# A change to a kernel

A Trainium2 kernel in raw Bass. Each change is traced through the code before it is run; then its result is given, and at the end why.

## The inputs

From the reference program:

~~~python
kernel_name = 'mk_lm_tower_d1_tok_ids512_r4_daef56'
~~~

The reference program's inputs, by name, type and shape:

~~~text
x: int32 [16, 256]
fside_BS_position: float32 [16, 256]
L0_tok_embeddings: float32 [3072, 128]
L0_tok_centers: float32 [3072]
L0_tok_log_variances: float32 [3072]
L0_attn_W_DQ: float32 [128, 64]
L0_attn_W_UQ: float32 [64, 256]
L0_attn_W_QR: float32 [64, 256]
L0_attn_W_DKV: float32 [128, 128]
L0_attn_W_UK: float32 [128, 64]
L0_attn_W_UV: float32 [128, 128]
L0_attn_W_KR: float32 [128, 64]
L0_attn_W_VR: float32 [128, 512]
L0_attn_W_O: float32 [512, 128]
L0_attn_q_ln_w: float32 [64]
L0_attn_kv_ln_w: float32 [128]
L0_attn_q_head_norm_w: float32 [64]
L0_attn_k_head_norm_w: float32 [64]
L0_ffn_w1: float32 [64, 128, 256]
L0_ffn_b1: float32 [64, 256]
L0_ffn_w2: float32 [64, 256, 128]
L0_ffn_b2: float32 [64, 128]
L0_ffn_router_w: float32 [128, 64]
L0_ffn_router_b: float32 [64]
~~~

## The kernel

This version passes the check below. Parts that the changes do not touch are left out, as marked.

~~~python
from contextlib import ExitStack
from dataclasses import dataclass
import numpy as np
import concourse.bass as bass
from concourse import mybir
F32 = mybir.dt.float32
F32R = mybir.dt.float32r
I32 = mybir.dt.int32
ACT = mybir.ActivationFunctionType
ALU = mybir.AluOpType
AX = mybir.AxisListType
P = 128
# ... lines 13 to 22 left out
EXPERTS, HIDDEN, ACTIVE = 64, 256, 42
DROPPED = EXPERTS - ACTIVE
RMS_EPS = 1e-6
LN_EPS = 1e-5
MARK = -3.0e38
# ... lines 28 to 32 left out
WRING = 4
SPLIT_EARLY = 2
PARTS = 2
BLOCKS = 24
# ... lines 37 to 47 left out
LOW_AT, MIDDLE_AT, HIGH_AT = 34816, 53760, 135680
def after(eng, sem, value):
    if not isinstance(value, int) or value > 0:
        eng.wait_ge(sem, value)
# ... lines 52 to 74 left out
def in_range(t, n):
    return not isinstance(t, int) or 0 <= t < n
def lm_tower(nc, tok, pos, emb, centers, logvar, w_dq, w_uq, w_qr, w_dkv, w_uk, w_uv, w_kr, w_vr, w_o,
             q_ln, kv_ln, q_hn, k_hn, w1, b1, w2, b2_rev, router_rev, router_b_rev, rope_cos, rope_sin, out):
    comb_rows = nc.dram_tensor("comb_rows", [EXPERTS, TOKENS], F32, kind="Internal").ap()
    by_slot = nc.dram_tensor("by_slot", [ROWS, P], F32, kind="Internal").ap()
    mixed_rows = nc.dram_tensor("mixed_rows", [SPILL, DIM], F32, kind="Internal").ap()
    with ExitStack() as whole:
# ... lines 83 to 92 left out
        with ExitStack() as attention:
# ... lines 94 to 113 left out
            source = part("source", [P, TILES], I32)
# ... lines 115 to 117 left out
            with ExitStack() as tower:
# ... lines 119 to 124 left out
                spent, flag_of = embed_by_block(nc, tok, pos, centers, logvar, emb, e, ident, ones, ones_row, causal,
                                                npos, wsum, rsum, source, flag, by_slot, mixed, mixed_rows, stored,
                                                scattered, load_weights)
                embed_general(nc, e, h, ident, npos, wsum, rsum, source, mixed_rows, stored, flag_of, spent)
            with ExitStack() as mid:
# ... lines 130 to 142 left out
                low = Place(nc, LOW_AT)
                middle = Place(nc, MIDDLE_AT)
                high = Place(nc, HIGH_AT)
                f = expert_buffers(nc, mid, low, high)
                b1_t = low("b1_t", [P, HIDDEN // P, EXPERTS])
                x_hi = middle("x_hi", [P, TOKENS], F32R)
                x_lo = middle("x_lo", [P, TOKENS], F32R)
                comb_t = middle("comb_t", [EXPERTS, TOKENS])
# ... lines 151 to 157 left out
                last_heads = front(nc, block, mid, h, ident, ones, w, w_loaded, wsum, rsum, source, mixed_rows, stored,
# ... lines 159 to 165 left out
def load_attention(sp, w, loaded, w_dq, w_uq, w_qr, w_dkv, w_uk, w_uv, w_kr, w_vr, w_o, q_ln, kv_ln, q_hn, k_hn,
                   rope_cos, rope_sin):
    def load(to, source):
        sp.dma_start(to, source).then_inc(loaded, 16)
# ... lines 170 to 196 left out
    assert len(issued) == LOADS_OF_ATTENTION
def embed_buffers(nc, ctx):
    def sb(name, shape):
        return ctx.enter_context(nc.sbuf_tensor(name, shape, F32))
# ... lines 201 to 205 left out
def embed_by_block(nc, tok, pos, centers, logvar, emb, e, ident, ones, ones_row, causal, npos, wsum, rsum, source, flag,
                   by_slot, mixed, mixed_rows, stored, scattered, load_weights):
    QUADS = TILES // QUAD
    LOADS = SLOT_TILES // QUAD
    table = e["table"]
    with ExitStack() as ctx:
        def sb(name, shape, dt=F32):
            return ctx.enter_context(nc.sbuf_tensor("b_" + name, shape, dt))
        def sem(name):
            handle = ctx.enter_context(nc.semaphore("b_" + name))
            numbers.append(handle.num)
            return handle
# ... lines 218 to 245 left out
        left = sb("left", [P, QUAD, P])
# ... lines 247 to 258 left out
        ps_b = ctx.enter_context(nc.psum_tensor("b_ps_b", [P, 512], F32))
# ... lines 260 to 328 left out
        def _(pool):
# ... lines 330 to 341 left out
            pool.affine_select(out=earlier[:], in_=ones[:], compare_op=ALU.is_gt, fill=0.0, base=0,
                               pattern=[[1, P]], channel_multiplier=-1).then_inc(masks, 1)
            pool.affine_select(out=goes_on[:], in_=ones[:, 0:1].unsqueeze(2).broadcast_to([P, BLOCKS, TILES]),
                               compare_op=ALU.is_gt, fill=0.0, base=0, pattern=[[0, BLOCKS], [1, TILES]],
# ... lines 346 to 385 left out
        def _(dve):
# ... lines 387 to 398 left out
            dve.scalar_tensor_tensor(out=abs_rows[:], in0=tok_f[:], scalar=CHR_JUMP, in1=pos_rows[:],
                                     op0=ALU.mult, op1=ALU.add).then_inc(abs_ready, 1)
            dve.wait_ge(blocks_in, 32)
            dve.tensor_reduce(edges[:, 0:1], blocks[:, 0, :], AX.X, ALU.min)
            mark(dve.tensor_reduce(edges[:, 1:2], blocks[:, 0, :], AX.X, ALU.max))
# ... lines 404 to 414 left out
            dve.tensor_reduce(counts[:], own[:], AX.X, ALU.add).then_inc(counted, 1)
            dve.wait_ge(masks, 3)
            link(dve.tensor_tensor_scan(rank[:].rearrange("p b t -> p (b t)"),
                                        goes_on[:].rearrange("p b t -> p (b t)"),
                                        own[:].rearrange("p b t -> p (b t)"), 0.0, ALU.mult, ALU.add))
            find_block(range(QUADS // 2, QUADS))
            dve.wait_ge(based, 1)
            link(dve.tensor_tensor(rank[:], rank[:], over_tiles(ps_b[:, 0:BLOCKS]), ALU.add))
            link(dve.tensor_tensor(rank[:], rank[:], own[:], ALU.mult))
            link(dve.tensor_reduce(place[:], rank[:].rearrange("p b t -> p t b"), AX.X, ALU.add))
            dve.tensor_scalar(known[:], place[:], 1.0, None, ALU.is_ge)
            link(dve.scalar_tensor_tensor(out=slot[:], in0=tokpos[:, 0, :], scalar=float(SLOTS), in1=place[:],
                                          op0=ALU.mult, op1=ALU.add))
            dve.scalar_tensor_tensor(out=held[:], in0=place[:], scalar=float(SLOTS), in1=known[:], op0=ALU.is_le,
                                     op1=ALU.mult)
            link(dve.scalar_tensor_tensor(out=slot[:], in0=slot[:], scalar=-1.0, in1=spill[:], op0=ALU.add,
                                          op1=ALU.subtract))
            link(dve.tensor_tensor(slot[:], slot[:], held[:], ALU.mult))
            link(dve.tensor_tensor(slot[:], slot[:], spill[:], ALU.add))
            dve.tensor_copy(dest[:], slot[:])
            dve.tensor_scalar(source[:], slot[:], float(SPILL - 1), None, ALU.min).then_inc(dest_ready, 1)
            for q in range(QUADS):
# ... lines 437 to 448 left out
                for k in tiles:
                    last = dve.match_replace(left[:, k, :], top_a[:, k, :], z[:, b, k, :], MARK)
                link(last)
                for k in tiles:
                    last = dve.max(top_b[:, q * QUAD + k, :], left[:, k, :])
# ... lines 454 to 462 left out
            link(dve.tensor_reduce(edges[:, 2:3], blocks[:, 1, :], AX.X, ALU.max))
# ... lines 464 to 469 left out
            low, high, weakest = (over_tiles(ps_b[:, edges_at][:, k * BLOCKS:(k + 1) * BLOCKS]) for k in range(3))
            position = over_blocks(tokpos[:, 1, :])
            dve.tensor_tensor(far[:], low, position, ALU.subtract)
# ... lines 473 to 476 left out
            link(dve.scalar_tensor_tensor(out=far[:], in0=own[:], scalar=MASKED, in1=far[:], op0=ALU.mult, op1=ALU.add))
            link(dve.tensor_reduce(nearest[:], far[:].rearrange("p b t -> p t b"), AX.X, ALU.max))
# ... lines 479 to 482 left out
            dve.tensor_reduce(doubts[:], doubt[:], AX.X, ALU.max).then_inc(doubts_ready, 1)
            dve.wait_ge(chosen, TILES)
            link(dve.reciprocal(rsum[:], wsum[:]))
# ... lines 486 to 544 left out
    assert numbers == list(range(numbers[0], numbers[-1] + 1))
    return range(numbers[0], numbers[-1] + 1), flag_of
def embed_general(nc, e, h, ident, npos, wsum_out, rsum_out, source, mixed_rows, stored, flag_of, spent):
# ... lines 548 to 550 left out
    with ExitStack() as ctx:
        def sb(name, shape, dt=F32):
            return ctx.enter_context(nc.sbuf_tensor("g_" + name, shape, dt))
        def sem(name):
            return ctx.enter_context(nc.semaphore("g_" + name))
# ... lines 556 to 584 left out
        def _(act):
            def square(t, r):
                if in_range(t, TILES):
                    after(act, chosen, t - (RING - 1))
# ... lines 589 to 593 left out
            def copy_out(t, k):
                if in_range(t, TILES):
                    act.wait_ge(turned, t * PARTS + (k + 1))
                    after(act, product, (t - 1) * PARTS + (k + 1))
# ... lines 598 to 613 left out
        def _(pool):
# ... lines 615 to 617 left out
            def body(pool):
                pool.iota(source[:], pattern=[[P, TILES]], base=0, channel_multiplier=1)
# ... lines 620 to 624 left out
        def _(dve):
            def select(t, r):
# ... lines 627 to 629 left out
                link(dve.match_replace(z[:, r, :], top_a[:], z[:, r, :], MARK))
                link(dve.max(top_b[:], z[:, r, :]))
                link(dve.memset(top_b[:, TOPK - 8:8], MARK))
                link(dve.match_replace(z[:, r, :], top_b[:], z[:, r, :], MARK))
                dve.scalar_tensor_tensor(out=gauss[:, r, :], in0=z[:, r, :], scalar=MARK, in1=gauss[:, r, :],
# ... lines 635 to 637 left out
            def step(t, r):
# ... lines 639 to 641 left out
                if in_range(done, TILES):
                    link = chained(dve, fin_step, done)
                    link(dve.reciprocal(rsum[:, ro:ro + 1], wsum[:, ro:ro + 1]))
# ... lines 645 to 659 left out
        def _(pe):
            def turn(t, r, k):
                if in_range(t, TILES):
                    pe.wait_ge(chosen, t + 1)
                    after(pe, copied, (t - 1) * PARTS + (k + 1))
# ... lines 665 to 668 left out
            def multiply(t, b, k):
                if in_range(t, TILES):
                    if k == 0:
                        after(pe, tile_done, t - 1)
# ... lines 673 to 685 left out
def front(nc, block, signals, h, ident, ones, w, w_loaded, wsum, rsum, source, mixed_rows, stored, rows_back, qk, v_all,
          rms, rms_ready, res_added, tile_copied):
    QUADS = TILES // QUAD
# ... lines 689 to 698 left out
    with ExitStack() as ctx:
        def sb(name, shape, dt=F32):
            return ctx.enter_context(nc.sbuf_tensor("p_" + name, shape, dt))
        def sem(name):
            return signals.enter_context(nc.semaphore("p_" + name))
# ... lines 704 to 762 left out
        def square(act, n):
            if in_range(n, TILES):
                act.wait_ge(roped, n + 2)
                after(act, head_sums, n - 2)
# ... lines 767 to 771 left out
        def sum_up(dve, n):
            if in_range(n, TILES):
                dve.wait_ge(squared, n + 2)
                dve.tensor_reduce(hs[:, n // QUAD % 2, both_in_quad(n), :], sq[:, n % 4:n % 4 + 2], AX.X, ALU.add
                                  ).then_inc(head_sums, 2)
        def head_means(dve, q):
            if in_range(q, QUADS):
                b = q % 2
                dve.wait_ge(head_sums, (q + 1) * QUAD)
                dve.scalar_tensor_tensor(out=hs[:, b, :, 0:HEADS], in0=hs[:, b, :, 0:HEADS], scalar=1.0 / HD,
                                         in1=eps_q[:, b].unsqueeze(2).broadcast_to([P, QUAD, HEADS]),
                                         op0=ALU.mult, op1=ALU.add)
                dve.tensor_scalar(hs[:, b, :, HEADS:NH], hs[:, b, :, HEADS:NH], 1.0 / HD, RMS_EPS, ALU.mult,
                                  ALU.add).then_inc(hs_ready, 1)
        def head_rms(dve, q):
            if in_range(q, QUADS):
                dve.wait_ge(h_rooted, q + 1)
                dve.reciprocal(rms[:, q * QUAD:(q + 1) * QUAD, :], h_root[:]).then_inc(rms_ready, 1)
        @block.gpsimd
        def _(pool):
            for k in range(HRING):
                pool.wait_ge(stored[k], 16 * STORES_OF)
            for t in range(TILES):
                if t % QUAD == 0 and t // QUAD >= AHEAD:
                    pool.wait_ge(x_normed, t // QUAD - AHEAD + 1)
                pool.indirect_dma_start(h[:, t, :], None, mixed_rows,
                                        bass.IndirectOffsetOnAxis(ap=source[:, t:t + 1], axis=0)
                                        ).then_inc(rows_back[t // QUAD], 16)
        @block.scalar
        def _(act):
# ... lines 802 to 805 left out
            def norm_x(q):
                if in_range(q, QUADS):
                    act.wait_ge(ln_ready, q + 1)
                    after(act, x_turned, q)
# ... lines 810 to 817 left out
            def copy_c(q):
                if in_range(q, QUADS):
                    act.wait_ge(c_ready, q + 1)
                    after(act, ss_ready, q)
# ... lines 822 to 864 left out
        def _(dve):
            mark, settle, link = chain(dve, dve_step, 0)
            def statistics(q):
                if in_range(q, QUADS):
# ... lines 869 to 876 left out
                    dve.tensor_tensor(var_eps[:, b], mean_var[:, b, :, 1], eps_w[:, at], ALU.add
                                      ).then_inc(var_ready, 1)
            def deviations(q):
                if in_range(q, QUADS):
                    b = q % 2
                    dve.wait_ge(x_rooted, q + 1)
                    link(dve.reciprocal(rstd[:, b], x_root[:, b]))
                    dve.scalar_tensor_tensor(out=shift[:, b], in0=mean_var[:, b, :, 0], scalar=-1.0, in1=rstd[:, b],
                                             op0=ALU.mult, op1=ALU.mult).then_inc(ln_ready, 1)
            def latent_means(q):
                if in_range(q, QUADS):
                    after(dve, hs_ready, q - 1)
                    dve.wait_ge(ss_ready, q + 1)
                    dve.tensor_scalar(eps_q[:, q % 2], ps_cqs[:, SS_Q:SS_Q + QUAD], RMS_EPS / LQ, RMS_EPS * RMS_EPS,
                                      ALU.mult, ALU.add)
                    dve.tensor_scalar(kv_mean[:], ps_cqs[:, SS_KV:SS_KV + QUAD], 1.0 / LKV, RMS_EPS, ALU.mult, ALU.add
                                      ).then_inc(kv_mean_ready, 1)
            def latent_rms(q):
                if in_range(q, QUADS):
                    dve.wait_ge(kv_rooted, q + 1)
                    dve.reciprocal(kv_rms[:, q % 2], kv_root[:]).then_inc(kv_ready, 1)
            def residual(n):
                if in_range(n, TILES):
                    t = tile_of(n)
                    dve.wait_ge(products, n + 1)
                    dve.scalar_tensor_tensor(out=h[:, t, :], in0=h[:, t, :], scalar=rsum[:, t:t + 1],
                                             in1=ps_rkv[:, n % SLOTS_OF, RES_AT], op0=ALU.mult, op1=ALU.add
                                             ).then_inc(res_added, 1)
            def rotate(n):
                if in_range(n, TILES):
# ... lines 907 to 910 left out
                    after(dve, roped, n)
# ... lines 912 to 917 left out
                    dve.tensor_tensor(pair[:, :, :, DN:HD], turned_cos[:], turned_sin[:], ALU.add).then_inc(roped, 2)
# ... lines 919 to 933 left out
            deviations(0)
            statistics(1)
            deviations(1)
            latent_means(0)
            statistics(2)
            deviations(2)
            latent_rms(0)
            for s in range(1, QUADS + 1):
# ... lines 942 to 952 left out
                deviations(s + 2)
# ... lines 954 to 958 left out
        def _(pe):
# ... lines 960 to 969 left out
            def turn_x(q):
                if in_range(q, QUADS):
                    pe.wait_ge(x_normed, q + 1)
                    after(pe, c_copied, q)
# ... lines 974 to 976 left out
            def latents(q):
                if in_range(q, QUADS):
                    pe.wait_ge(x_copied, q + 1)
                    after(pe, kv_mean_ready, q)
# ... lines 981 to 994 left out
            def pair(n):
                if in_range(n, TILES):
# ... lines 997 to 1000 left out
                    after(pe, tile_copied, n + 2 - SLOTS_OF)
# ... lines 1002 to 1013 left out
            turn_x(0)
            for s in range(QUADS + 1):
# ... lines 1016 to 1020 left out
                turn_x(s + 1)
# ... lines 1022 to 1029 left out
def attend(nc, block, signals, h, ident, causal, w_out, k_scale, qk, v_all, rms, rms_ready, res_added, tile_copied, qkn, v_s, q_t,
# ... lines 1031 to 1033 left out
    with ExitStack() as ctx:
        def sb(name, shape, dt=F32):
            return ctx.enter_context(nc.sbuf_tensor(name, shape, dt))
        def sem(name):
            return signals.enter_context(nc.semaphore(name))
# ... lines 1039 to 1049 left out
        router = make_router(banks_s[0:2], banks_s[2:4], banks_p)
# ... lines 1051 to 1140 left out
        def _(pool):
            def norm_qk(u, r):
                if in_range(u, UNITS):
                    after(pool, q_turned, u - 1)
# ... lines 1145 to 1147 left out
            def copy_v(u, r):
                if in_range(u, UNITS):
                    q, s = r % 2, r // 2 % 2
                    after(pool, mixed, u - 2 - q)
# ... lines 1152 to 1161 left out
                copy_v(u - 3, (r - 3) % 4)
                norm_p(u - 3, (r - 3) % 4)
            pool.wait_ge(rms_ready, 1)
            norm_qk(0, 0)
            norm_qk(1, 1)
            all_steps(pool, step)
        @block.vector
        def _(dve):
            def copy_q(u, r):
                if in_range(u, UNITS):
                    dve.wait_ge(q_turned, u + 1)
                    dve.tensor_copy(q_t[:, r % 2], ps_qy[:]).then_inc(q_copied, 1)
            def copy_o(u):
                if in_range(u, UNITS):
                    dve.wait_ge(mixed, u + 1)
                    dve.tensor_copy(o_t[:], ps_ko[:]).then_inc(o_copied, 1)
            def add_y(u):
                if in_range(u, UNITS):
                    dve.wait_ge(y_ready, u + 1)
                    dve.tensor_tensor(h[:, u, :], h[:, u, :], ps_qy[:, 0, :], ALU.add).then_inc(y_added, 1)
            def copy_far(u, r):
                if in_range(u, UNITS) and r % 2:
                    dve.wait_ge(scored, u + 1)
                    dve.tensor_copy(sm[:, r, :, 0:P], ps_s[:, :, 0:P])
            def mask(u, r):
                if in_range(u, UNITS):
                    q = r % 2
                    dve.wait_ge(scored, u + 1)
                    if q:
                        after(dve, p_turned, blocks_before(u - 4, r) + q + 1)
                    dve.tensor_tensor(sm[:, r, :, q * P:(q + 1) * P], ps_s[:, :, q * P:(q + 1) * P],
                                      causal[:].unsqueeze(1).broadcast_to([P, HEADS, P]), ALU.add
                                      ).then_inc(masked, 1)
            def maximum(u, r):
                if in_range(u, UNITS):
                    dve.wait_ge(masked, u + 1)
                    dve.tensor_reduce(neg_max[:, r, :], sm[:, r, :, 0:(r % 2 + 1) * P], AX.X, ALU.max, negate=True
                                      ).then_inc(max_ready, 1)
            def invert(u, r):
                if in_range(u, UNITS):
                    dve.wait_ge(exp_done, u + 1)
                    dve.reciprocal(rinv[:, r, :], rowsum[:, r, :]).then_inc(rinv_ready, 1)
            def statistics(u, slot):
                if in_range(u, UNITS):
                    hold(dve, y_added, u + 1)
                    if not isinstance(u, int) or u > 0:
                        hold(dve, mv_ready, u)
                    dve.bn_stats(stats[:], h[:, u, :]).then_inc(stats_ready, 1)
                    if slot == 0:
                        after(dve, mv_copied, u // 4)
                    hold(dve, stats_ready, u + 1)
                    dve.bn_aggr(mv_ring[:, slot, :], stats[:]).then_inc(mv_ready, 1)
            def step(u, r):
                copy_o(u - 5)
                if isinstance(u, int) and u == UNITS + 3:
                    router.maximum(dve, 0)
                    router.probabilities(dve, 0)
                copy_q(u, r)
                maximum(u - 1, (r - 1) % 4)
                copy_far(u, r)
                mask(u, r)
                invert(u - 2, (r - 2) % 4)
                add_y(u - 5)
                statistics(u - 5, (r - 5) % 4)
                if isinstance(u, int) and u == 0:
                    last_head_sums(dve)
                if isinstance(u, int) and u == 1:
                    last_head_rms(dve)
                if isinstance(u, int) and u == UNITS + 1:
                    dve.wait_ge(mv_copied, UNITS // 4 - 1)
                    router.shifted_of(dve, 0)
                    router.deviations(dve, 0)
                if isinstance(u, int) and u == UNITS + 3:
                    router.choose(dve, 0)
                    router.maximum(dve, 1)
            all_steps(dve, step)
        @block.tensor
        def _(pe):
            def project_out(u):
                if in_range(u, UNITS):
                    pe.wait_ge(o_copied, u + 1)
                    for j in range(GROUP):
                        last = pe.matmul(ps_qy[:, 0, :], o_t[:, j, :], w_out[:, j, :], start=(j == 0),
                                         stop=(j == GROUP - 1))
                    last.then_inc(y_ready, 1)
            def turn_p(u, r, k):
                if in_range(u, UNITS):
                    if k == 0:
                        pe.wait_ge(p_normed, u + 1)
                    after(pe, p_copied, blocks_before(u, r) + k)
                    for n in range(HEADS):
                        last = pe.transpose(ps_p[:, n, :], sm[:, r, n, k * P:(k + 1) * P], ident[:])
                    last.then_inc(p_turned, 1)
            def turn_q(u, r):
                if in_range(u, UNITS):
                    after(pe, y_added, u - 5)
                    after(pe, q_copied, u)
                    for j in range(GROUP):
                        last = pe.transpose(ps_qy[:, j, :], qkn[:, r % 2, KV * j:KV * (j + 1), :]
                                            .rearrange("p n d -> p (n d)"), ident[:])
                    last.then_inc(q_turned, 1)
            def turn_k(u, r):
                if in_range(u, UNITS):
                    pe.wait_ge(qk_normed, u + 1)
                    after(pe, o_copied, u - 5)
                    after(pe, k_copied, u)
                    pe.transpose(ps_ko[:, 0, :], qkn[:, r % 2, HEADS:NH, :].rearrange("p n d -> p (n d)"), ident[:]
                                 ).then_inc(k_turned, 1)
            def mix(u, r):
                if in_range(u, UNITS):
                    q, s = r % 2, r // 2 % 2
                    if in_range(u + 5, UNITS):
                        pe.wait_ge(k_copied, u + 6)
                    else:
                        pe.wait_ge(o_copied, u)
                    pe.wait_ge(v_ready, u + 1)
                    pe.wait_ge(p_copied, blocks_before(u, r) + q + 1)
                    for k in range(q + 1):
                        for g in range(KV):
                            at = slice(g * HD, (g + 1) * HD)
                            last = pe.matmul(ps_ko[at, :, :].rearrange("p j q -> p (j q)"), v_s[:, s, k, at],
                                             p_t[:, k, g * GROUP:(g + 1) * GROUP, :].rearrange("p j q -> p (j q)"),
                                             start=(k == 0), stop=(k == q))
                    last.then_inc(mixed, 1)
            def score(u, r):
                if in_range(u, UNITS):
                    q, s = r % 2, r // 2 % 2
                    pe.wait_ge(q_copied, u + 1)
                    pe.wait_ge(k_copied, u + 1)
                    after(pe, masked, u)
                    for n in (n for pair in range(GROUP) for n in (pair, pair + GROUP)):
                        at = slice(n // GROUP * HD, (n // GROUP + 1) * HD)
                        last = pe.matmul(ps_s[:, n, 0:(q + 1) * P], q_t[at, q, n % GROUP, :],
                                         k_t[at, s, 0:(q + 1) * P], start=True, stop=True)
                    last.then_inc(scored, 1)
            def step(u, r):
                v = u - 4
                turn_p(v, r, 0)
                turn_k(u + 1, (r + 1) % 4)
                score(u, r)
                if r % 2:
                    turn_p(v, r, 1)
                project_out(u - 5)
                if isinstance(u, int) and u in (UNITS + 2, UNITS + 3):
                    pe.wait_ge(masked, UNITS)
                    router.turn_x(pe, u - (UNITS + 2))
                mix(v, r)
                if isinstance(u, int) and u in (UNITS + 2, UNITS + 3):
                    router.logit(pe, u - (UNITS + 2))
                turn_q(u + 1, (r + 1) % 4)
            turn_k(0, 0)
            turn_q(0, 0)
            pe.wait_ge(res_added, TILES)
            pe.wait_ge(tile_copied, TILES)
            all_steps(pe, step)
        return router, qk_normed, y_ready, mv_copied
class Place:
    def __init__(self, nc, at):
        self.nc, self.at = nc, at
    def __call__(self, name, shape, dt=F32):
        size = 4
        for n in shape[1:]:
            size = size * n
        handle = self.nc.alloc_sbuf_tensor_at(name, shape, dt, offset=self.at)
        self.at = self.at + (size + 31) // 32 * 32
        return handle
@dataclass
class Routing:
    load_router: object
    root: object
    norm: object
    warm_exp: object
    copy_x: object
    first_exps: object
    second_exps: object
    weigh: object
    copy_comb: object
    low_x: object
    shifted_of: object
    deviations: object
# ... lines 1342 to 1347 stand in the diff
    turn_b1: object
    turn_comb: object
    hi_ready: object
    x_used: object
    exp_one: object
    b1_copied: object
    comb_copied: object
def routing(nc, signals, sb, ps_x, ps_l, ps_c, h, ident, ones_row, router_rev, router_b_rev, mv, rstd, x_hi, x_lo,
            comb_t, f, b1_t):
# ... lines 1357 to 1362 stand in the diff
    rw = sb("rw", [P, EXPERTS])
    rb = sb("rb", [1, EXPERTS])
    shifted = sb("r_shifted", [P, TILES])
    root_of = sb("r_root", [P, TILES])
    shift = sb("r_shift", [P, TILES])
    warm = sb("r_warm", [P, 1])
    xn = sb("r_xn", [P, 2, QT, DIM])
    x_s = sb("x_s", [P, 2, GT])
    neg_max = sb("r_neg_max", [P, 2, QT])
    e1 = sb("e1", [P, 2, QT, EXPERTS])
    s1 = sb("s1", [P, 2, QT])
    neg_s1 = sb("neg_s1", [P, QT])
    neg_r1 = sb("neg_r1", [P, 2, QT])
# ... lines 1376 to 1382 stand in the diff
    r2 = sb("r2", [P, 2, QT])
    loads = sem("r_loads")
    var_eps = sem("r_var_eps")
    rooted = sem("r_rooted")
    ln_step = sem("r_ln_step")
    ln_ready = sem("r_ln_ready")
    normed = sem("r_normed")
    turned = sem("r_turned")
    x_copied = sem("r_x_copied")
    hi_ready = sem("hi_ready")
    x_used = sem("x_used")
    logits = sem("logits")
# ... lines 1395 to 1400 stand in the diff
    r2_ready = sem("r2_ready")
    comb_ready = sem("comb_ready")
    comb_turned = sem("comb_turned")
    comb_copied = sem("comb_copied")
    b1_turned = sem("b1_turned")
    b1_copied = sem("b1_copied")
    def cols(q):
        return slice(q * GT, (q + 1) * GT)
    def spread(of_tile):
        return of_tile.unsqueeze(2).broadcast_to([P, QT, EXPERTS])
    def load_router(sp):
        sp.dma_start(rw[:], router_rev).then_inc(loads, 16)
        sp.dma_start(rb[:], router_b_rev.rearrange("(a n) -> a n", a=1)).then_inc(loads, 16)
    def root(act, part):
        act.wait_ge(var_eps, part + 1)
        act.activation(root_of[:, PART_TILES[part]], shifted[:, PART_TILES[part]], ACT.Sqrt).then_inc(rooted, 1)
    def norm(act, q):
        if in_range(q, QUADS):
            act.wait_ge(ln_ready, 2 if q == QUADS - 1 else 1)
            after(act, turned, q - 1)
            for k in range(QT):
                t = q * QT + k
                last = act.activation(xn[:, q % 2, k, :], h[:, t, :], ACT.Identity, scale=rstd[:, t:t + 1],
                                      bias=shift[:, t:t + 1])
            last.then_inc(normed, 1)
    def warm_exp(act):
        act.activation(warm[:], root_of[:, 0:1], ACT.Exp, scale=0.0)
    def copy_x(act, q):
        if in_range(q, QUADS):
            b = q % 2
            act.wait_ge(turned, q + 1)
            after(act, x_used, q - 1)
            act.activation(x_s[:, b], ps_x[b], ACT.Copy).then_inc(x_copied, 1)
            act.activation(x_hi[:, cols(q)], ps_x[b], ACT.Copy).then_inc(hi_ready, 1)
    def first_exps(act, q):
        if in_range(q, QUADS):
            b = q % 2
            act.wait_ge(max_ready, q + 1)
            for k in range(QT):
                last = act.activation(e1[:, b, k, :], ps_l[b][:, k * EXPERTS:(k + 1) * EXPERTS], ACT.Exp,
                                      bias=neg_max[:, b, k:k + 1], accum_out=s1[:, b, k:k + 1])
            last.then_inc(exp_one, 1)
    def second_exps(act, q):
        if in_range(q, QUADS):
            b = q % 2
            act.wait_ge(p_ready, q + 1)
            for k in range(QT):
                last = act.activation(e2[:, b, k, :], neg_p[:, b, k, :], ACT.Exp, scale=-1.0,
                                      bias=neg_r1[:, b, k:k + 1])
            last.then_inc(exp_two, 1)
    def weigh(act, q):
        if in_range(q, QUADS):
            b = q % 2
            act.wait_ge(r2_ready, q + 1)
            after(act, comb_turned, q - 1)
            for k in range(QT):
                last = act.activation(comb[:, b, k, :], top[:, b, k, :], ACT.Copy, scale=r2[:, b, k:k + 1])
            last.then_inc(comb_ready, 1)
    def copy_comb(act, q):
        if in_range(q, QUADS):
            act.wait_ge(comb_turned, q + 1)
            act.activation(comb_t[:, cols(q)], ps_c[q % 2][0:EXPERTS], ACT.Copy).then_inc(comb_copied, 1)
    def low_x(pool, q):
        pool.wait_ge(hi_ready, q + 1)
        pool.tensor_tensor(x_lo[:, cols(q)], x_s[:, q % 2], x_hi[:, cols(q)].bitcast(F32), ALU.subtract
                           ).then_inc(x_used, 1)
    def shifted_of(dve, part):
        at = PART_TILES[part]
        dve.tensor_scalar(shifted[:, at], mv[:, at, 1], LN_EPS, None, ALU.add).then_inc(var_eps, 1)
    def deviations(dve, part):
        at = PART_TILES[part]
        dve.wait_ge(rooted, part + 1)
        dve.reciprocal(rstd[:, at], root_of[:, at]).then_inc(ln_step, 1)
        dve.wait_ge(ln_step, part + 1)
        dve.scalar_tensor_tensor(out=shift[:, at], in0=mv[:, at, 0], scalar=-1.0, in1=rstd[:, at], op0=ALU.mult,
                                 op1=ALU.mult).then_inc(ln_ready, 1)
    def maximum(dve, q):
        if in_range(q, QUADS):
            b = q % 2
            dve.wait_ge(logits, q + 1)
            dve.tensor_reduce(neg_max[:, b], ps_l[b][:, 0:QT * EXPERTS].rearrange("p (k e) -> p k e", k=QT),
                              AX.X, ALU.max, negate=True).then_inc(max_ready, 1)
    def probabilities(dve, q):
        if in_range(q, QUADS):
            b = q % 2
# ... lines 1486 to 1505 stand in the diff
                if op == "marks":
                    last = dve.memset(low[:, tiles.start:tiles.stop, DROPPED - taken:8], MARK)
                for k in tiles:
# ... lines 1509 to 1524 stand in the diff
                        ).then_inc(b1_copied, 1)
    def turn_x(pe, q):
        if in_range(q, QUADS):
            pe.wait_ge(normed, q + 1)
            after(pe, hi_ready, q - 1)
            for k in range(QT):
                last = pe.transpose(ps_x[q % 2][:, k * P:(k + 1) * P], xn[:, q % 2, k, :], ident[:])
            last.then_inc(turned, 1)
    def logit(pe, q):
        if in_range(q, QUADS):
            b = q % 2
            pe.wait_ge(loads, 32)
            after(pe, exp_one, q - 1)
            pe.matmul(ps_l[b][:, 0:QT * EXPERTS], ones_row[:],
                      rb[:].unsqueeze(1).broadcast_to([1, QT, EXPERTS]), start=True, stop=False)
            pe.wait_ge(x_copied, q + 1)
            for k in range(QT):
                last = pe.matmul(ps_l[b][:, k * EXPERTS:(k + 1) * EXPERTS], x_s[:, b, k * P:(k + 1) * P], rw[:],
                                 start=False, stop=(k == QT - 1))
            last.then_inc(logits, 1)
    def turn_b1(pe):
        pe.wait_ge(f["b1_in"], 16)
        for c in range(HC):
            last = pe.transpose(ps_c[1][:, c * EXPERTS:(c + 1) * EXPERTS], f["b1_rows"][:, c * P:(c + 1) * P],
                                ident[0:EXPERTS, 0:EXPERTS])
        last.then_inc(b1_turned, 1)
    def turn_comb(pe, q):
        if in_range(q, QUADS):
            after(pe, comb_copied, q - 1)
            pe.wait_ge(comb_ready, q + 1)
            for k in range(QT):
# ... lines 1556 to 1562 stand in the diff
    @block.sync
    def _(sp):
        def write_rows(q):
            at = slice(q * GT, (q + 1) * GT)
            sp.wait_ge(router.comb_copied, q + 1)
            sp.dma_start(comb_rows[:, at], comb_t[:, at]).then_inc(f["rows_out"], 16)
        sp.wait_ge(qk_normed, TILES)
        router.load_router(sp)
        loader.biases(sp)
        sp.wait_ge(y_ready, TILES)
        for r in range(WRING):
            loader.weights(sp, r, r)
        for q in range(GROUPS):
            write_rows(q)
        sp.wait_ge(f["rows_out"], 16 * GROUPS)
        for r in range(WRING):
            loader.row(sp, 0, r, r)
        for q in range(GROUPS, QUADS):
            write_rows(q)
    @block.scalar
    def _(act):
        for s in range(1, QUADS):
            router.first_exps(act, s + 1)
            router.copy_x(act, s + 2)
            router.weigh(act, s - 1)
            router.norm(act, s + 3)
            router.copy_comb(act, s - 2)
            router.second_exps(act, s + 1)
            if s == 1:
                router.root(act, 1)
# ... lines 1593 to 1608 stand in the diff
                dve.wait_ge(mv_copied, TILES // 4)
# ... lines 1610 to 1615 stand in the diff
        for s in range(QUADS):
            router.turn_x(pe, s + 2)
            router.logit(pe, s + 2)
            if s == 2:
                pe.wait_ge(router.b1_copied, 1)
            router.turn_comb(pe, s - 1)
def expert_buffers(nc, ctx, low, high):
    def sem(name):
        return ctx.enter_context(nc.semaphore(name))
    return {
        "w_raw": low("w_raw", [P, WRING, 2, HIDDEN]),
        "w_hi": low("w_hi", [P, WRING, 2, HIDDEN], F32R),
        "w_lo": high("w_lo", [P, WRING, 2, HIDDEN], F32R),
        "c_row": high("c_row", [P, WRING, SWEEP_TOKENS]),
        "b1_rows": low("b1_rows", [EXPERTS, HIDDEN]),
        "b2_rows": low("b2_rows", [EXPERTS, DIM]),
        "b1_in": sem("b1_in"),
        "b2_in": sem("b2_in"),
        "w_in": [sem(f"w_in{k}") for k in range(WRING)],
        "row_in": [sem(f"row_in{k}") for k in range(WRING)],
        "rows_out": sem("rows_out"),
        "hi_copied": sem("hi_copied"),
        "w_split": sem("w_split"),
    }
class ExpertLoads:
    def __init__(self, f, comb_rows, w1, b1, w2, b2_rev):
        self.f, self.comb_rows, self.w1, self.b1, self.w2, self.b2_rev = f, comb_rows, w1, b1, w2, b2_rev
    def biases(self, sp):
        sp.dma_start(self.f["b1_rows"][:], self.b1).then_inc(self.f["b1_in"], 16)
        sp.dma_start(self.f["b2_rows"][:], self.b2_rev).then_inc(self.f["b2_in"], 16)
    def weights(self, sp, e, r):
        w_raw, w_in = self.f["w_raw"], self.f["w_in"][r]
        sp.dma_start(w_raw[:, r, 0, :], self.w1[e]).then_inc(w_in, 16)
        sp.dma_start(w_raw[:, r, 1, :].rearrange("p (c n) -> p c n", n=DIM),
                     self.w2[e].rearrange("(c p) n -> p c n", p=P)).then_inc(w_in, 16)
    def row(self, sp, w, e, r):
        row = self.comb_rows[bass.ds(EXPERTS - 1 - e, 1), bass.ds(w * SWEEP_TOKENS, SWEEP_TOKENS)]
        sp.dma_start(self.f["c_row"][:, r, :], row.broadcast_to([P, SWEEP_TOKENS])).then_inc(self.f["row_in"][r], 16)
def split_weights(pool, f, e, r, loaded, free=None):
    w_raw, w_hi, w_lo = f["w_raw"], f["w_hi"], f["w_lo"]
    pool.wait_ge(f["w_in"][r], loaded)
    if free is not None:
        free()
    pool.tensor_copy(w_hi[:, r], w_raw[:, r]).then_inc(f["hi_copied"], 1)
    pool.wait_ge(f["hi_copied"], e + 1)
    pool.tensor_tensor(w_lo[:, r], w_raw[:, r], w_hi[:, r].bitcast(F32), ALU.subtract).then_inc(f["w_split"], 1)
def experts(nc, block, signals, middle, high, h, ident, x_hi, x_lo, comb_t, f, loader, b1_t, act_out, scaled, router,
            out):
    LAG = 4
    RING = LAG
    STEPS = GROUPS * EXPERTS
    BODY = GROUPS * WRING
    ROUNDS = EXPERTS // WRING
    HC = HIDDEN // P
    GTILES = GT // P
    with ExitStack() as ctx:
        def sem(name):
            return signals.enter_context(nc.semaphore(name))
        w_hi, w_lo, c_row, b2_rows, b2_in, row_in, w_split = (
            f[k] for k in ("w_hi", "w_lo", "c_row", "b2_rows", "b2_in", "row_in", "w_split"))
        s_hi = middle("s_hi", [P, RING, HC, GT], F32R)
        s_lo = middle("s_lo", [P, RING, HC, GT], F32R)
        y_t = high("y_t", [P, GROUPS, GT])
        warm = high("f_warm", [P, 1])
        ps_h = ctx.enter_context(nc.psum_tensor("f_ps_h", [P, 2, HC, GT], F32))
        ps_y = ctx.enter_context(nc.psum_tensor("f_ps_y", [P, GROUPS, GT], F32))
        hidden = sem("hidden")
        gelu_done = sem("gelu_done")
        scaled_ready = sem("scaled_ready")
# ... lines 1685 to 1696 left out
        def _(sp):
            def load(w, e, r):
                hold(sp, w_split, w * EXPERTS + e - (WRING - 1))
                loader.weights(sp, e, r)
                hold(sp, scaled_ready, (w * EXPERTS + e) * GROUPS - (WRING - 1) * GROUPS)
# ... lines 1702 to 1708 left out
            with sp.Fori(1, ROUNDS) as i:
# ... lines 1710 to 1712 left out
            for w in range(1, SWEEPS):
                with sp.Fori(0, ROUNDS) as i:
# ... lines 1715 to 1720 left out
        def _(pool):
# ... lines 1722 to 1727 left out
            with pool.Fori(1, SWEEPS * ROUNDS) as i:
# ... lines 1729 to 1768 left out
        def _(dve):
# ... lines 1770 to 1779 left out
            def low(S, r):
# ... lines 1781 to 1783 left out
            def add_y(w, g):
                dve.wait_ge(y_turned, w * GROUPS + (g + 1))
                tiles = slice(w * (GROUPS * GTILES) + g * GTILES, w * (GROUPS * GTILES) + (g + 1) * GTILES)
                dve.tensor_tensor(h[:, tiles, :], h[:, tiles, :], ps_y[:, g, :].rearrange("p (t d) -> p t d", d=DIM),
                                  ALU.add).then_inc(y_added, 1)
            for w in range(SWEEPS):
                start = w * STEPS
                rows = w * (16 * ROUNDS)
                for r in range(BODY):
# ... lines 1793 to 1795 left out
                    if w or r:
                        low(start + (r - 1), (r - 1) % BODY)
                with dve.Fori(1, STEPS // BODY) as i:
                    for r in range(BODY):
                        scale(start + i * BODY + r, rows + i * 16 + 16, r, True)
                        low(start + i * BODY + (r - 1), (r - 1) % BODY)
            low(SWEEPS * STEPS - 1, BODY - 1)
# ... lines 1803 to 1805 left out
        def _(pe):
# ... lines 1807 to 1843 left out
            for w in range(SWEEPS):
                start = w * STEPS
                for r in range(BODY):
                    if LAG <= r < LAG + GROUPS:
                        after(pe, y_added, (w - 1) * GROUPS + (r - LAG + 1))
# ... lines 1849 to 1854 left out
                    if w == 0 and r == LAG - 1:
                        router.turn_comb(pe, LAST)
                    first(start + r, w * EXPERTS + r // GROUPS, w, r, w > 0 or r >= 2)
# ... lines 1858 to 1861 left out
                with pe.Fori(1, STEPS // BODY) as i:
                    for r in range(BODY):
                        at = start + i * BODY
                        second(at + (r - LAG), (r - LAG) % BODY, False, False)
                        first(at + r, w * EXPERTS + i * WRING + r // GROUPS, w, r, True)
# ... lines 1867 to 1907 left out
~~~

## The check

Each version is built for the chip and then run in the instruction-level simulator with its race detector on. The run must end, and the outputs must be finite and agree with the reference within bounds. A version can fail by a data race, a semaphore race, a deadlock, NaN or inf, wrong values, a read of memory that it has not written, or a refusal by the build. The simulator fills memory that was never written with NaN and refuses most reads of bytes that still belong to an earlier tile.

## Change 1, to the kernel above

~~~diff
--- before.py
+++ after.py
@@ -1342,6 +1342,9 @@
     maximum: object
     probabilities: object
     choose: object
+    negate: object
+    keep_top: object
+    sum_top: object
     copy_b1: object
     turn_x: object
     logit: object
@@ -1357,6 +1360,7 @@
     QT = GT // P
     QUADS = TILES // QT
     HC = HIDDEN // P
+    ROUNDS = 7
     PART_TILES = (slice(0, TILES - QT), slice(TILES - QT, TILES))
     def sem(name):
         return signals.enter_context(nc.semaphore(name))
@@ -1376,7 +1380,7 @@
     neg_p = sb("neg_p", [P, 2, QT, EXPERTS])
     comb = sb("comb", [P, 2, QT, EXPERTS])
     e2 = sb("e2", [P, 2, QT, EXPERTS])
-    left = sb("left", [P, QT, EXPERTS])
+    left = sb("left", [P, 2, QT, EXPERTS])
     low = sb("low", [P, QT, 8])
     top = sb("top", [P, 2, QT, EXPERTS])
     s2 = sb("s2", [P, QT])
@@ -1395,6 +1399,9 @@
     max_ready = sem("r_max_ready")
     exp_one = sem("exp_one")
     p_step = sem("p_step")
+    r1_ready = sem("r1_ready")
+    top_kept = sem("top_kept")
+    s2_step = sem("s2_step")
     p_ready = sem("p_ready")
     exp_two = sem("exp_two")
     top_step = sem("top_step")
@@ -1486,20 +1493,38 @@
             dve.wait_ge(exp_one, q + 1)
             dve.scalar_tensor_tensor(out=neg_s1[:], in0=s1[:, b], scalar=-2.0, in1=s1[:, b], op0=ALU.mult,
                                      op1=ALU.add).then_inc(p_step, 1)
-            dve.wait_ge(p_step, 2 * q + 1)
-            dve.reciprocal(neg_r1[:, b], neg_s1[:]).then_inc(p_step, 1)
-            dve.wait_ge(p_step, 2 * q + 2)
-            dve.tensor_tensor(neg_p[:, b], e1[:, b], spread(neg_r1[:, b]), ALU.mult).then_inc(p_ready, 1)
+            dve.wait_ge(p_step, q + 1)
+            dve.reciprocal(neg_r1[:, b], neg_s1[:]).then_inc(r1_ready, 1)
+    def negate(pool, q):
+        if in_range(q, QUADS):
+            b = q % 2
+            pool.wait_ge(r1_ready, q + 1)
+            after(pool, top_step, (q - 1) * 2 * ROUNDS)
+            pool.tensor_tensor(neg_p[:, b], e1[:, b], spread(neg_r1[:, b]), ALU.mult).then_inc(p_ready, 1)
+    def keep_top(pool, q):
+        b = q % 2
+        pool.wait_ge(top_step, (q + 1) * 2 * ROUNDS)
+        pool.wait_ge(exp_two, q + 1)
+        after(pool, comb_ready, q - 1)
+        pool.scalar_tensor_tensor(out=top[:, b], in0=left[:, b], scalar=MARK, in1=e2[:, b], op0=ALU.is_gt,
+                                  op1=ALU.mult).then_inc(top_kept, 1)
+    def sum_top(dve, q):
+        dve.wait_ge(top_kept, q + 1)
+        dve.tensor_reduce(s2[:], top[:, q % 2], AX.X, ALU.add).then_inc(s2_step, 1)
+        dve.wait_ge(s2_step, q + 1)
+        after(dve, comb_ready, q - 1)
+        dve.reciprocal(r2[:, q % 2], s2[:]).then_inc(r2_ready, 1)
     def choose(dve, q):
         b = q % 2
         halves = (range(0, QT // 2), range(QT // 2, QT))
         rounds = [(taken, op) for taken in range(0, DROPPED, 8) for op in ("max", "marks", "take")
                   if op != "marks" or DROPPED - taken < 8]
-        before = q * (2 * len(rounds) + 2)
-        after(dve, comb_ready, q - 1)
+        before = q * 2 * len(rounds)
+        assert len(rounds) == ROUNDS
+        after(dve, top_kept, q - 1)
         dve.wait_ge(p_ready, q + 1)
         for n, (taken, op) in enumerate(rounds):
-            source = left if taken else neg_p[:, b]
+            source = left[:, b] if taken else neg_p[:, b]
             for half, tiles in enumerate(halves):
                 if n:
                     dve.wait_ge(top_step, before + 2 * (n - 1) + half + 1)
@@ -1509,16 +1534,8 @@
                     if op == "max":
                         last = dve.max(low[:, k, :], source[:, k, :])
                     if op == "take":
-                        last = dve.match_replace(left[:, k, :], low[:, k, :], source[:, k, :], MARK)
+                        last = dve.match_replace(left[:, b, k, :], low[:, k, :], source[:, k, :], MARK)
                 last.then_inc(top_step, 1)
-        dve.wait_ge(top_step, before + 2 * len(rounds))
-        dve.wait_ge(exp_two, q + 1)
-        dve.scalar_tensor_tensor(out=top[:, b], in0=left[:], scalar=MARK, in1=e2[:, b], op0=ALU.is_gt,
-                                 op1=ALU.mult).then_inc(top_step, 1)
-        dve.wait_ge(top_step, before + 2 * len(rounds) + 1)
-        dve.tensor_reduce(s2[:], top[:, b], AX.X, ALU.add).then_inc(top_step, 1)
-        dve.wait_ge(top_step, before + 2 * len(rounds) + 2)
-        dve.reciprocal(r2[:, b], s2[:]).then_inc(r2_ready, 1)
     def copy_b1(dve):
         dve.wait_ge(b1_turned, 1)
         dve.tensor_copy(b1_t[:], ps_c[1][:, 0:HC * EXPERTS].rearrange("p (c e) -> p c e", c=HC)
@@ -1556,7 +1573,7 @@
                 last = pe.transpose(ps_c[q % 2][0:EXPERTS, k * P:(k + 1) * P], comb[:, q % 2, k, :], ident[:])
             last.then_inc(comb_turned, 1)
     return Routing(load_router, root, norm, warm_exp, copy_x, first_exps, second_exps, weigh, copy_comb, low_x,
-                   shifted_of, deviations, maximum, probabilities, choose, copy_b1, turn_x, logit, turn_b1, turn_comb,
+                   shifted_of, deviations, maximum, probabilities, choose, negate, keep_top, sum_top, copy_b1, turn_x, logit, turn_b1, turn_comb,
                    hi_ready, x_used, exp_one, b1_copied, comb_copied)
 def route(block, router, qk_normed, y_ready, mv_copied, comb_t, comb_rows, f, loader):
     QUADS = TOKENS // GT
@@ -1593,16 +1610,24 @@
         router.copy_comb(act, QUADS - 2)
     @block.gpsimd
     def _(pool):
-        for q in range(QUADS):
-            router.low_x(pool, q)
+        router.low_x(pool, 0)
+        router.negate(pool, 0)
+        router.low_x(pool, 1)
+        for q in range(QUADS - 1):
+            router.negate(pool, q + 1)
+            router.keep_top(pool, q)
+            if q + 2 < QUADS:
+                router.low_x(pool, q + 2)
         for r in range(SPLIT_EARLY):
             split_weights(pool, f, r, r, 32)
+        router.keep_top(pool, QUADS - 1)
     @block.vector
     def _(dve):
         router.probabilities(dve, 1)
         router.copy_b1(dve)
         for q in range(1, QUADS):
             router.maximum(dve, q + 1)
+            router.sum_top(dve, q - 1)
             router.choose(dve, q)
             router.probabilities(dve, q + 1)
             if q == 1:
@@ -1610,6 +1635,7 @@
                 router.shifted_of(dve, 1)
             if q == 2:
                 router.deviations(dve, 1)
+        router.sum_top(dve, QUADS - 1)
     @block.tensor
     def _(pe):
         router.turn_b1(pe)
~~~

### Trace

1. Hunks in order.
- `Routing` gains `negate`, `keep_top`, `sum_top`.
- `ROUNDS = 7` is added.
- `left` becomes `[P, 2, QT, EXPERTS]`.
- Semaphores `r1_ready`, `top_kept`, `s2_step` are added.
- `probabilities` keeps only the two small operations. The `neg_p` product moves to Pool as `negate`.
- `choose` loses its tail. The `top` product moves to Pool as `keep_top`. The `s2` sum and `r2` reciprocal move to `sum_top` on the Vector engine.
- `before` becomes `q * 2 * len(rounds)`, and `left` is indexed by `b`.
- The constructor call gains three arguments.
- The Pool queue of `route` is re-ordered; the Vector queue gains `sum_top(q - 1)` and a last `sum_top(QUADS - 1)`.

2. Sizes and names. `rounds` covers taken 0, 8, 16, and `DROPPED` is 22. The marks round exists only for 16 (22 - 16 = 6 < 8), so there are 2 + 2 + 3 = 7 rounds; the assert holds. Each round increments `top_step` twice, 14 per quad. The constructor order matches the fields: choose, negate, keep_top, sum_top, copy_b1. With `MIDDLE_AT` 53760 and 4096 tokens, x_hi, x_lo and comb_t (16384 bytes each) plus s_hi and s_lo (16384 each) end at 135680, which is `HIGH_AT`. So QUADS = 8 and QT = 4 fit the constants. `left` grows by 4*64*4 = 1024 bytes. Where the router's `sb` places it is left out, so the total cannot be formed.

3. Are the moved operands legal? `negate` reads e1 and a broadcast of neg_r1, both SBUF, and writes SBUF. `keep_top` reads left and e2 and writes top, all SBUF. The Trainium skill (GPSIMD Engine Reference) forbids only PSUM operands here; the PSUM sources ps_l and ps_x stay with ScalarE and VectorE. `tensor_tensor` on Pool stands in `low_x`. No printed Pool line uses `scalar_tensor_tensor` with `is_gt`, and the Trainium skill does not say whether Pool takes it. This remains an open build risk, not a finding.

4. First trip: can `choose(0)` in `attend` starve? It waits p_ready 1, now from Pool's `negate(0)` in `route`, after Pool's attention steps. Those steps do not need `choose(0)`: on the Vector queue it sits at u = UNITS + 3, after the unit work of that step. `low_x(0)` needs hi_ready 1 from `copy_x(0)`, and `negate(0)` needs r1_ready 1 from `probabilities(0)`, issued before `choose(0)`. Both functions take the same kind of `block`, and the old code already used `low_x` of `route` to release `copy_x`. The tail of the ScalarE attention stream is left out. On the printed lines the wait is met.

5. Trip q = 0 of the Pool loop. `negate(1)` waits r1_ready 2; its top_step argument is 0, so that wait is skipped. `probabilities(1)` is the first Vector operation of `route` and needs only exp_one 2. `keep_top(0)` waits top_step 14 and exp_two 1. `choose(0)` gives 14; `second_exps(0)` needs p_ready 1. Then `low_x(2)` needs hi_ready 3.
Vector trip q = 1: `maximum(2)`, then `sum_top(0)` on top_kept 1, then `choose(1)` on p_ready 2 and top_kept 0, then `probabilities(2)`. ScalarE s = 1: `copy_x(3)` waits x_used 2, given by `low_x(1)` before the loop; `weigh(0)` waits r2_ready 1 from `sum_top(0)`. All close.

6. Middle trip. ScalarE s = 4: `copy_x(6)` waits x_used 5, given by `low_x(4)` at Pool trip 2 after `keep_top(2)`. That needs top_step 42, exp_two 3 and comb_ready 1: `choose(2)`, `second_exps(2)` at s = 1, `weigh(0)` at s = 1. Before it, `negate(3)` needs r1_ready 4 from `probabilities(3)` in Vector trip 2, whose exp_one 4 is `first_exps(3)` at s = 2. `weigh(3)` at s = 4 needs r2_ready 4 from `sum_top(3)` in Vector trip 4, after `maximum(5)`; that needs `logit(5)` at PE step 3 and `copy_x(5)` at s = 3. No edge points forward in a circle.

7. Last trip. Pool q = 6: `negate(7)`, `keep_top(6)`, no low_x; then two `split_weights`, then `keep_top(7)`. The splits wait w_in 32; Sync issues those loads after y_ready, before any `write_rows`. `keep_top(7)` waits top_step 112 = 8*14 and exp_two 8. `second_exps(7)` runs at s = 6. The last `sum_top(7)` yields r2_ready 8. ScalarE in `route` ends with `copy_comb(6)`, which needs `turn_comb(6)` and through it `weigh(6)`, which needs `sum_top(6)`. So the late `keep_top(7)` blocks nothing earlier; the last `weigh` is left out.

8. Buffers reused at distance 2, old reader against new writer.
- neg_p: `negate(q)` waits top_step (q-1)*14, so `choose(q-2)` has finished. Does `second_exps(q-2)` also end first? `keep_top(q-2)` waited exp_two q-1 earlier on Pool's queue. Closed.
- e1: `first_exps(q+2)` waits max_ready q+3. `maximum(q+2)` follows `choose(q)`, which waited p_ready q+1, the end of `negate(q)`.
- neg_r1: `probabilities(q+2)` follows `sum_top(q)` in one trip; top_kept q+1 implies exp_two q+1, so the removed `exp_two` wait is replaced.
- e2: `second_exps(q)` waits p_ready, hence r1_ready from `probabilities(q)`, which follows `sum_top(q-2)` and so `keep_top(q-2)`.
- left: `choose(q)` waits top_kept q-1, the end of `keep_top(q-2)`.
- top: `keep_top(q)` waits comb_ready q-1; `weigh(q-2)` had waited r2_ready, behind the sum.
- r2: `sum_top` waits comb_ready q-1 before writing.

9. Single buffers. neg_s1: `probabilities(q)`'s reciprocal increments r1_ready, which reaches the Vector queue through p_ready in `choose(q)` before the next write. low: the last take of `choose(q)` is covered by top_step 14(q+1), then top_kept, waited by `sum_top(q)` before `choose(q+1)`. s2: reciprocal(q-1) precedes `choose(q)`; the PSUM page of the Trainium skill calls the VectorE queue strict FIFO, and `sum_top(q)` waits for work behind it. Read after write is guarded: p_step q+1 before the reciprocal, s2_step q+1 before r2.

10. Could cross-core Pool reads go stale? `keep_top` and `negate` keep each partition on its own core, and neither reads the other's output. Each new semaphore has one incrementing engine, and its thresholds match one increment per quad; top_step still alternates halves in order.

11. Values. `neg_p`, `top`, `s2` and `r2` keep their formulas; left[:, b] is fully written in the first take (n = 1) before later reads.

12. Weighing. No cycle, missed count or unordered pair is found. The riskiest new access is Pool's write of neg_p[b] against ScalarE's read two quads back, closed by `pool.wait_ge(exp_two, q + 1)` in the earlier `keep_top`. What remains is acceptance of `scalar_tensor_tensor` on Pool and the unseen placement of 1024 more bytes. The forecast is a pass, with a build refusal as the main alternative.

Verdict before the run: it passes the check (chance of passing: 66 in 100).

### Result

The version was refused by the build.

~~~text
ValueError: I-5216: Engine Pool is invalid for TensorScalarPtr instruction. Must be DVE. A scalar_tensor_tensor runs only on the Vector engine (DVE), and the compiler refuses the program. Use nc.vector.scalar_tensor_tensor
  line 163, in lm_tower: route(block, router, qk_normed, y_ready, mv_copied, comb_t, comb_rows, f, loader)
  line 1611, in route: @block.gpsimd
  line 1618, in _: router.keep_top(pool, q)
  line 1509, in keep_top: pool.scalar_tensor_tensor(out=top[:, b], in0=left[:, b], scalar=MARK, in1=e2[:, b], op0=ALU.is_gt,
~~~

## Trying a fix

The build refuses line 1509, `pool.scalar_tensor_tensor(out=top[:, b], ...`, reached through `router.keep_top(pool, q)` on line 1618: Pool is invalid for that instruction, which runs only on the Vector engine. The change set this off by moving the `top` product from `choose` to Pool. Steps 3 and 12 left exactly this as an open risk. A repair has to form the same product on Pool in another instruction kind. A kept entry of `left` equals `neg_p`; a dropped one is `MARK`, far below it. So `left >= neg_p` gives the same 0 or 1 as `left > MARK`, and two `tensor_tensor` calls suffice. The second reads what the first wrote, so in this patch `top_kept` counts both, with a wait between them. No other printed Pool line has this form.

~~~diff
--- before.py
+++ after.py
@@ -1507,8 +1507,9 @@
         pool.wait_ge(exp_two, q + 1)
         after(pool, comb_ready, q - 1)
-        pool.scalar_tensor_tensor(out=top[:, b], in0=left[:, b], scalar=MARK, in1=e2[:, b], op0=ALU.is_gt,
-                                  op1=ALU.mult).then_inc(top_kept, 1)
+        pool.tensor_tensor(top[:, b], left[:, b], neg_p[:, b], ALU.is_ge).then_inc(top_kept, 1)
+        pool.wait_ge(top_kept, 2 * q + 1)
+        pool.tensor_tensor(top[:, b], top[:, b], e2[:, b], ALU.mult).then_inc(top_kept, 1)
     def sum_top(dve, q):
-        dve.wait_ge(top_kept, q + 1)
+        dve.wait_ge(top_kept, 2 * (q + 1))
         dve.tensor_reduce(s2[:], top[:, q % 2], AX.X, ALU.add).then_inc(s2_step, 1)
         dve.wait_ge(s2_step, q + 1)
@@ -1522,5 +1523,5 @@
         before = q * 2 * len(rounds)
         assert len(rounds) == ROUNDS
-        after(dve, top_kept, q - 1)
+        after(dve, top_kept, 2 * (q - 1))
         dve.wait_ge(p_ready, q + 1)
         for n, (taken, op) in enumerate(rounds):
~~~

Pool's `tensor_tensor` already stands in `low_x`, so the refused form is gone. `top_kept` reaches 2 * (q + 1) per quad, and both Vector waits follow it. The new read of `neg_p[:, b]` ends before `negate(q + 2)`, whose `r1_ready` lies behind `sum_top(q)`. The new risk is that the build rejects a comparison in a Pool `tensor_tensor`; the 1024 more bytes of `left` remain unplaced. A pass is more likely than not. Chance of passing: 74 in 100.

The patched version was refused by the build.

~~~text
AssertionError: tensor_tensor on nc.gpsimd: is_ge with in0 dt.float32, in1 dt.float32 and out dt.float32 has no Pool-engine datapath: with a floating-point out the Pool engine runs only pow, or add, subtract and mult on floating-point inputs (neuron-cc: NCC_IBIR766 "the Pool engine only supports pow/add/subtract/mult for float TensorTensor", or NCC_IXCG966 / NCC_IXCG083 when in0 is a 32- or 64-bit integer); use nc.vector.tensor_tensor
  line 163, in lm_tower: route(block, router, qk_normed, y_ready, mv_copied, comb_t, comb_rows, f, loader)
  line 1612, in route: @block.gpsimd
  line 1619, in _: router.keep_top(pool, q)
  line 1509, in keep_top: pool.tensor_tensor(top[:, b], left[:, b], neg_p[:, b], ALU.is_ge).then_inc(top_kept, 1)
~~~

### A second try, on top of the first

The first try named the cause rightly, but its patch fell short: line 1509 now holds `pool.tensor_tensor(..., ALU.is_ge)`, and the message limits Pool with a floating-point output to pow, add, subtract and mult. No float comparison can run in that `tensor_tensor`, so this try takes the mask from permitted arithmetic. After `choose`, slots 6 and 7 of `low` still hold the mark, since `DROPPED - taken` is 6 in the last round. Subtracting slot 7 from `left` gives 0 for a dropped entry; for a kept one, in -1 to 0, it rounds to the mark's magnitude. With `MARK`, products near 3e38 would overflow the sum over 42 experts. A mark of -2^30 avoids that, and its power-of-two factor cancels between `top` and `r2`. Keeping Pool's product this way preserves the change.

~~~diff
--- before.py
+++ after.py
@@ -1362,4 +1362,5 @@
     HC = HIDDEN // P
     ROUNDS = 7
+    DROP_MARK = -2.0 ** 30
     PART_TILES = (slice(0, TILES - QT), slice(TILES - QT, TILES))
     def sem(name):
@@ -1507,5 +1508,6 @@
         pool.wait_ge(exp_two, q + 1)
         after(pool, comb_ready, q - 1)
-        pool.tensor_tensor(top[:, b], left[:, b], neg_p[:, b], ALU.is_ge).then_inc(top_kept, 1)
+        pool.tensor_tensor(top[:, b], left[:, b], low[:, :, 7:8].broadcast_to([P, QT, EXPERTS]), ALU.subtract
+                           ).then_inc(top_kept, 1)
         pool.wait_ge(top_kept, 2 * q + 1)
         pool.tensor_tensor(top[:, b], top[:, b], e2[:, b], ALU.mult).then_inc(top_kept, 1)
@@ -1531,10 +1533,10 @@
                     dve.wait_ge(top_step, before + 2 * (n - 1) + half + 1)
                 if op == "marks":
-                    last = dve.memset(low[:, tiles.start:tiles.stop, DROPPED - taken:8], MARK)
+                    last = dve.memset(low[:, tiles.start:tiles.stop, DROPPED - taken:8], DROP_MARK)
                 for k in tiles:
                     if op == "max":
                         last = dve.max(low[:, k, :], source[:, k, :])
                     if op == "take":
-                        last = dve.match_replace(left[:, b, k, :], low[:, k, :], source[:, k, :], MARK)
+                        last = dve.match_replace(left[:, b, k, :], low[:, k, :], source[:, k, :], DROP_MARK)
                 last.then_inc(top_step, 1)
     def copy_b1(dve):
~~~

Pool now runs only `subtract` and `mult` on float tensors, as the message permits. Pool's new read of `low` waits on all of `choose(q)`, and `choose(q + 1)` overwrites `low` only after `sum_top(q)` has waited for both `top_kept` increments. Sums stay below 2^36, so no overflow arises. Remaining risks are the placement of the larger `left`, and a race that the two refusals hid. They weigh less than the closed fault. Chance of passing: 84 in 100.

The patched version passed the check.

The run confirms that Pool accepts `subtract` and `mult` here, and that the mark of -2^30 with its factor carried into `r2` stays within the bounds; the patched version was not run on a chip. The patch cures the fault for the check. `keep_top` and `sum_top` stay as the change placed them. It gives up the single fused instruction: Pool issues two with a wait between them. The first try said that a repair has to form the product on Pool; that is too strict, since the first message itself names `nc.vector.scalar_tensor_tensor`, which would take that part of the change back. No hunk was tested alone.

## Why change 1 failed

The first message decides the case: a `scalar_tensor_tensor` may be built only on the Vector engine, and operand placement and semaphore counts play no part in this refusal. Before the change the product was issued on `dve`, which protected it. The second refusal adds a rule: an accepted instruction kind still has its own list of operators on Pool, and a float comparison is not on the list for `tensor_tensor`.

On a chip. The build refuses this version, so no program exists and nothing reaches a chip.

The trace in hindsight. Step 3 reached the right instruction but left it open: "This remains an open build risk, not a finding." Step 12 then forecast a pass anyway.

The printed code gave a warning: every other printed `scalar_tensor_tensor`, in `probabilities`, `deviations`, `head_means`, `residual` and the embedding code, is issued on `dve`, as the one in `choose` was before the change, while printed Pool compute lines use `tensor_tensor`, `tensor_copy`, `affine_select` and `iota`. That pattern is a warning and no proof; the rule itself is stated by the message. Step 3 narrowed its remark to "with `is_gt`", although no printed Pool line outside `keep_top` issues `scalar_tensor_tensor` with any operator.

The counts in steps 2 and 5 to 7 (14 `top_step` increments per quad, 112 at the end) recount correctly. The patched version keeps the queue order of the change and passed with the race detector on, which bears out the orderings of steps 4 to 10 as far as it shares them; it differs in the `top_kept` counts, the second Pool instruction and the read of `low`. It also keeps the larger `left`, so the placement of 1024 more bytes was no fault.

To carry over. When a change moves an instruction to another engine's queue, check that this engine accepts that instruction, and its operator on those dtypes, before tracing waits and buffers; here a Vector `scalar_tensor_tensor` was refused on Pool, while the `tensor_tensor` with `mult` moved in the same change stayed there in the patched version.
